# A change to a kernel

A Trainium2 kernel in Tile for eight cores. Each change is traced through the code before it is run; then its result is given, and at the end why.

## The reference

~~~python
import numpy as np
import jax
import jax.numpy as jnp
def _softmax(x, axis=-1):
    return jax.nn.softmax(x, axis=axis)
def _gelu(x):
    return jax.nn.gelu(x, approximate=True)
def _silu(x):
    return jax.nn.silu(x)
def _sigmoid(x):
    return jax.nn.sigmoid(x)
def _layernorm(x, axis=-1, eps=1e-05):
    m = jnp.mean(x, axis=axis, keepdims=True)
    v = jnp.var(x, axis=axis, keepdims=True)
    return (x - m) / jnp.sqrt(v + eps)
def _scatter_add(tgt, idx, src, axis=0):
    return tgt.at[idx].add(src)
def _segment_sum(src, seg, n):
    return jax.ops.segment_sum(src, seg, n)
kernel_name = 'mk_adj_preln_d1_adj_r2_39692c'
def setup_float32(seed: int=0):
    np.random.seed(seed)
    _w = jnp.asarray
    def _rec_inputs():
        import jax
        import jax.numpy as jnp
        _gk = jax.random.key(0)
        x = -0.001547 + 1.001 * jax.random.normal(jax.random.fold_in(_gk, 1), (64, 128, 128), jnp.float32)
        _w = (1.0 + jnp.arange(128, dtype=jnp.float32)) ** (-0.5)
        _w = _w / _w.mean()
        _pij = jnp.clip(0.125 * _w[:, None] * _w[None, :], 0.0, 1.0)
        _a = jax.random.uniform(jax.random.fold_in(_gk, 2), (64, 128, 128)) < _pij
        _a = jnp.logical_or(_a, jnp.swapaxes(_a, -1, -2))
        _a = jnp.logical_or(_a, jnp.eye(128, dtype=bool))
        _af = _a.astype(jnp.float32)
        _af = _af * jax.random.uniform(jax.random.fold_in(_gk, 3), (64, 128, 128), jnp.float32, 0.05, 4.99997)
        adj = _af
        return (x, adj)
    x, adj = _rec_inputs()
    def _L0_gnn_setup():
        import jax, jax.numpy as jnp
        import numpy as np
        B, N, NAB, NF, NG = (8, 128, 128, 128, 64)
        CUTOFF = 5.0
        LN2 = float(np.log(2.0))
        def ssp(x):
            return jax.nn.softplus(x) - LN2
        key = jax.random.key(0)
        ks = jax.random.split(key, 12)
        r = jax.random.normal(ks[0], (B, N, NAB), dtype=jnp.float32)
        e = jax.random.uniform(ks[1], (B, N, N), dtype=jnp.float32) * CUTOFF
        A = (jax.random.uniform(ks[2], (B, N, N)) < 0.3).astype(jnp.float32)
        s = 0.05
        W1 = jax.random.normal(ks[3], (NF, NG), dtype=jnp.float32) * s
        b1 = jnp.zeros((NF,), jnp.float32)
        W2 = jax.random.normal(ks[4], (NF, NF), dtype=jnp.float32) * s
        b2 = jnp.zeros((NF,), jnp.float32)
        Wa = jax.random.normal(ks[5], (NF, NAB), dtype=jnp.float32) * s
        Wd1 = jax.random.normal(ks[6], (NAB, NF), dtype=jnp.float32) * s
        bd1 = jnp.zeros((NAB,), jnp.float32)
        Wd2 = jax.random.normal(ks[7], (NAB, NAB), dtype=jnp.float32) * s
        bd2 = jnp.zeros((NAB,), jnp.float32)
        return {'r': r, 'e': e, 'A': A, 'W1': W1, 'b1': b1, 'W2': W2, 'b2': b2, 'Wa': Wa, 'Wd1': Wd1, 'bd1': bd1, 'Wd2': Wd2, 'bd2': bd2}
    _L0_gnn_all = _L0_gnn_setup()
    _L0_gnn_in = {k: v for k, v in _L0_gnn_all.items() if k in ('W1', 'b1', 'W2', 'b2', 'Wa', 'Wd1', 'bd1', 'Wd2', 'bd2')}
    del _L0_gnn_all
    return {'x': x, 'adj': adj, 'L0_gnn_W1': _L0_gnn_in['W1'], 'L0_gnn_b1': _L0_gnn_in['b1'], 'L0_gnn_W2': _L0_gnn_in['W2'], 'L0_gnn_b2': _L0_gnn_in['b2'], 'L0_gnn_Wa': _L0_gnn_in['Wa'], 'L0_gnn_Wd1': _L0_gnn_in['Wd1'], 'L0_gnn_bd1': _L0_gnn_in['bd1'], 'L0_gnn_Wd2': _L0_gnn_in['Wd2'], 'L0_gnn_bd2': _L0_gnn_in['bd2']}
def reference_float32(x, adj, L0_gnn_W1, L0_gnn_b1, L0_gnn_W2, L0_gnn_b2, L0_gnn_Wa, L0_gnn_Wd1, L0_gnn_bd1, L0_gnn_Wd2, L0_gnn_bd2):
    import jax
    import jax.numpy as jnp
    def _L0_gnn_ref(r, e, A, W1, b1, W2, b2, Wa, Wd1, bd1, Wd2, bd2):
        import jax, jax.numpy as jnp
        import numpy as np
        B, N, NAB, NF, NG = (8, 128, 128, 128, 64)
        CUTOFF = 5.0
        LN2 = float(np.log(2.0))
        def ssp(x):
            return jax.nn.softplus(x) - LN2
        offsets = jnp.linspace(0.0, CUTOFF, NG, dtype=jnp.float32)
        width = offsets[1] - offsets[0]
        coeff = -0.5 / (width * width)
        diff = e[:, :, :, None] - offsets
        g = jnp.exp(coeff * diff * diff)
        h = ssp(jnp.einsum('bijg,fg->bijf', g, W1) + b1)
        Wf = jnp.einsum('bijf,gf->bijg', h, W2) + b2
        rf = jnp.einsum('bjd,fd->bjf', r, Wa)
        Am = A[:, :, :, None]
        Wf = Wf * Am
        y = jnp.einsum('bjf,bijf->bif', rf, Wf * Am)
        y = ssp(jnp.einsum('bif,df->bid', y, Wd1) + bd1)
        y = jnp.einsum('bid,ed->bie', y, Wd2) + bd2
        return y
    h = jnp.maximum(_layernorm(x, axis=-1), 0.0)
    x = x + _L0_gnn_ref(h, adj, adj, L0_gnn_W1, L0_gnn_b1, L0_gnn_W2, L0_gnn_b2, L0_gnn_Wa, L0_gnn_Wd1, L0_gnn_bd1, L0_gnn_Wd2, L0_gnn_bd2)
    return x
_drawn_inputs = setup_float32
def setup_float32(seed=0):
    import zlib
    import numpy as np
    out = dict(_drawn_inputs(seed))
    spreads = {'L0_gnn_b1': (0.0, 0.1),
     'L0_gnn_b2': (0.0, 0.1),
     'L0_gnn_bd1': (0.0, 0.346),
     'L0_gnn_bd2': (0.0, 0.1)}
    factors = {}
    for name, (base, spread) in spreads.items():
        noise = np.random.default_rng([zlib.crc32(name.encode()), seed]).standard_normal(out[name].shape)
        drawn = base * np.exp(spread * noise) if base else spread * noise
        out[name] = jnp.asarray(drawn.astype(out[name].dtype))
    for name, factor in factors.items():
        out[name] = (out[name] * factor).astype(out[name].dtype)
    return out
def setup_inputs():
    return {k: jnp.asarray(v).astype(jnp.bfloat16) for k, v in setup_float32(0).items()}
def reference(**inputs):
    out = reference_float32(**{k: v.astype(jnp.float32) for k, v in inputs.items()})
    return jax.tree.map(lambda v: v.astype(jnp.bfloat16), out)
~~~

## The kernel

This version passes the check below. Parts that the changes do not touch are left out, as marked.

~~~python
import contextlib
import math
import numpy as np
import ml_dtypes
from concourse import mybir
import concourse.bass as bass
AF = mybir.ActivationFunctionType
OP = mybir.AluOpType
BF = mybir.dt.bfloat16
F32 = mybir.dt.float32
I32 = mybir.dt.int32
ET = mybir.EngineType
NB = 8
LN2 = math.log(2.0)
WIDTH = 5.0 / 63.0
GSCALE = math.sqrt(0.5) / WIDTH
MAGIC = 8388608.0
CH = 7
NG = 5
NS = NG * CH
NV = NG * 128
TARGET = 105000
IF_EXTRA = 60000
ZS = (4, (1,))
PHASES = (17,)
HSB = 10
NSBUF = 26
ACT_SQ = ()
class Plan:
    LAT = {"T": 200, "A": 210, "V": 150, "G": 150, "D": 0}
    def __init__(self, rings, target):
        self.ops, self.wr, self.rings, self.target = [], {}, rings, target
        self.users, self.avail = {}, {}
    def arrive(self, tok, t):
        self.avail[tok] = t
    def op(self, engs, fn, rd=(), wr=(), ring=(), mode=None, after=(), extra=0):
        i = len(self.ops)
        deps = {}
        for t in rd:
            for w in self.wr.get(t, ()):
                deps[w] = True
            if t not in self.wr and t not in self.avail:
                raise KeyError(t)
            self.users.setdefault(t, []).append(i)
        for a in after:
            deps.setdefault(a, False)
        for t in wr:
            self.wr.setdefault(t, []).append(i)
            self.users.setdefault(t, []).append(i)
        base = max([self.avail.get(t, 0) for t in rd], default=0)
        for r, t, off in ring:
            if i not in self.users.setdefault(t, []):
                self.users[t].append(i)
        self.ops.append(dict(engs=engs, fn=fn, deps=deps, ring=ring, mode=mode, base=base, extra=extra, i=i))
        return i
    def run(self, ifop):
# ... lines 57 to 76 left out
        def dep_time(i, e):
            t = ops[i]["base"]
            for d, data in ops[i]["deps"].items():
                if not data:
                    t = max(t, start[d])
                elif eng[d] == e:
                    t = max(t, fin[d] + (0 if e == "T" else 110))
                else:
                    t = max(t, fin[d] + self.LAT[eng[d]])
            return t
# ... lines 87 to 102 left out
        while ready:
# ... lines 104 to 136 left out
            else:
                start[i], fin[i], eng[i] = s, s + d, e
                free[e] = s + d
                if e == "A" and ops[i]["mode"]:
                    mode = ops[i]["mode"]
            for r, tok, off in ops[i]["ring"]:
                queue[r].append(tok)
            ready.remove(i)
            for x in succ[i]:
# ... lines 146 to 149 left out
        assert len(order) == n
        order.sort(key=lambda i: (start[i], i))
        self.start, self.fin, self.eng = start, fin, eng
        return order
def input_shard_spec():
    return {
        "x": (("core_a", "core_b", "hbm"), None, None),
        "adj": (("core_a", "core_b", "hbm"), None, None),
    }
def kernel(tc, ins, outs):
# ... lines 160 to 165 left out
    cst_np[:, 0:128] = np.eye(128)
    cst_np[:, 128:256] = (ar[:, None] <= ar[None]) - 256.0 * np.eye(128)
    cst_np[:, 256:384] = ar[:, None] < ar[None]
    cst_np[0, 384:512] = ar
    cst_np[0, 512:768] = -16.0
    ln2_hi = float(np.float32(-LN2).astype(bf))
    cst_np[:, 768:896] = ln2_hi
    cst_np[:, 896:1024] = -LN2 - ln2_hi
    cst_d = nc.inline_tensor(cst_np.astype(bf), name="cst_bf")
    fc_np = np.zeros((128, 8), np.float32)
    fc_np[:, 0:NG] = 16.0 * (7 - 128.0 * np.arange(NG)[None])
    fc_np[:, NG] = -GSCALE * WIDTH * (ar % 64)
    fc_d = nc.inline_tensor(fc_np, name="cst_f32")
    sel_np = np.zeros((128, 2 * CH, 64), np.float32)
    for k in range(2 * CH):
        sel_np[(k // CH) * 8 + k % CH, k, :] = 1.0
    sel_d = nc.inline_tensor(sel_np.reshape(128, 2 * CH * 64).astype(bf), name="cst_sel")
    PARTS = ((0,), (1, 2), (3, 4))
    NSB = NSBUF
    P = Plan({"mm": 2, "z": 3, "y": 1, "key": 6, "gt": 10, "hs": HSB, "o": 6, "zs": 2, "sq": 4, "sq2": 3, "ch": 1, "S": NSB, "r0": 1,
              "rT": 1}, TARGET)
    with (
        tc.sbuf_pool(name="const", bufs=1) as cp,
        tc.sbuf_pool(name="scat", bufs=NSB) as sp,
        tc.sbuf_pool(name="hbuf", bufs=3) as hp,
        tc.psum_pool(name="psA", bufs=2) as psA,
        tc.psum_pool(name="psZ", bufs=3) as psZ,
        tc.psum_pool(name="psY", bufs=1) as psY,
        tc.manual_schedule(engines={ET.PE, ET.Activation, ET.DVE, ET.Pool}),
    ):
        E = {"T": nc.tensor, "A": nc.scalar, "V": nc.vector, "G": nc.gpsimd}
        def copy(e, dst, src):
            (nc.scalar.copy if e == "A" else E[e].tensor_copy)(dst, src)
        warm = cp.tile([128, 1], BF, name="warm")
        nc.vector.memset(warm[:], 0.0)
        ones = cp.tile([128, 128], BF, name="ones")
        nc.vector.memset(ones[:], 1.0)
        adjN = [cp.tile([128, 4, 128], BF, name=f"adjN{gm}") for gm in range(2)]
        cst = cp.tile([128, 384], BF, name="cst")
        cst2 = cp.tile([128, 640], BF, name="cst2")
        fc = cp.tile([128, 8], F32, name="fc")
# ... lines 207 to 209 left out
        nc.sync.dma_start(out=adjN[1][:], in_=adj[4:8].rearrange("b i j -> i b j"))
        nc.scalar.dma_start(out=cst2[:], in_=cst_d[:, 384:1024])
        nc.scalar.activation(warm[:], warm[:], AF.Derivative_Erf)
        xN = cp.tile([128, NB, 128], BF, name="xN")
        nc.sync.dma_start(out=xN[:], in_=x.rearrange("b i j -> i b j"))
        wraw = cp.tile([128, 5, 128], BF, name="wraw")
# ... lines 216 to 219 left out
        sel = cp.tile([128, 2 * CH * 64], BF, name="sel")
        nc.sync.dma_start(out=sel[:], in_=sel_d[:, :])
        bcol = cp.tile([128, 2], BF, name="bcol")
        for n, k in enumerate(("b1", "bd1")):
            nc.sync.dma_start(out=bcol[:, n : n + 1], in_=ins["L0_gnn_" + k].rearrange("(p o) -> p o", o=1))
        brow = cp.tile([1, 2, 128], BF, name="brow")
        for n, k in enumerate(("b2", "bd2")):
            nc.sync.dma_start(out=brow[:, n, :], in_=ins["L0_gnn_" + k].rearrange("(o f) -> o f", o=1))
        xR = cp.tile([128, 2, 512], BF, name="xR")
# ... lines 229 to 231 left out
        )
        for t, v in (("adj0", 2600), ("adj1", 3600), ("cst", 2900), ("fc", 3700), ("xN", 5100), ("cst2", 5600),
                     ("wraw", 6600), ("sel", 8200), ("bcol", 8300), ("brow", 9200), ("xR", 10500)):
            P.arrive(t, v)
        ident = cst[:, 0:128]
        Upm = cst[:, 128:256]
        Ust = cst[:, 256:384]
        rowl = cst2[:, 0:128]
        rowr = cst2[:, 128:384]
        nln2 = (cst2[:, 384:512], cst2[:, 512:640])
        goff = fc[:, 0:NG]
        offb = fc[:, NG : NG + 1]
        iota = cp.tile([128, NV], F32, name="iota")
        X = [cp.tile([128, 4, 256], BF, name=f"X{gm}") for gm in range(2)]
        Pm = [cp.tile([128, NV], BF, name=f"Pm{b}") for b in range(NB)]
        nz = [cp.tile([128, 4, 128], BF, name=f"nz{gm}") for gm in range(2)]
        nch, nm1, nsq, nmid, b16, tot, ovf, sd, vv = (
            cp.tile([128, NB], F32, name=k) for k in ("nch", "nm1", "nsq", "nmid", "b16", "tot", "ovf", "sd", "vv")
        )
        nchb = cp.tile([128, NB], BF, name="nchb")
        rel = cp.tile([128, NB, NG], BF, name="rel")
        novf = cp.tile([128, 1], F32, name="novf")
        keep = cp.tile([128, 1], F32, name="keep")
        novi = cp.tile([128, 1], I32, name="novi")
        st = cp.tile([128, NB, 6], F32, name="st")
        mv = cp.tile([128, NB, 2], F32, name="mv")
        kc = [[cp.tile([128, 4, len(p), 8], F32, name=f"kc{gm}_{n}") for n, p in enumerate(PARTS)] for gm in range(2)]
        Dm = [[cp.tile([128, 4, 128], BF, name=f"Dm{gm}_{g}") for g in range(NG)] for gm in range(2)]
        A2P = [[cp.tile([128, 4, 128], BF, name=f"A2P{gm}_{g}") for g in range(NG)] for gm in range(2)]
        eT = [[cp.tile([128, 4, 128], BF, name=f"eT{gm}_{n}") for n in range(len(PARTS))] for gm in range(2)]
        part_of = {g: (n, p.index(g)) for n, p in enumerate(PARTS) for g in p}
        bc = cp.tile([128, 2], F32, name="bc")
        wT = cp.tile([128, 5, 128], BF, name="wT")
        W1T, W2T, WaT, Wd1T, Wd2T = (wT[:, n, :] for n in range(5))
        brep = cp.tile([128, 2, 128], F32, name="brep")
        xb = cp.tile([128, 2, 4, 128], F32, name="xb")
        iot = xb[:].rearrange("p g k e -> p (g k e)")[:, 0:NV].bitcast(I32)
        rf, rfb, A2T = (
            [cp.tile([128, 4, 128], BF, name=f"{k}{gm}") for gm in range(2)] for k in ("rf", "rfb", "A2T")
        )
        rfP = [[cp.tile([128, 4, 128], BF, name=f"rfP{gm}_{g}") for g in range(NG)] for gm in range(2)]
        yden = cp.tile([128, 2, 512], BF, name="yden")
        every = [cp.tile([128, 8, 512], BF, name="every")] * 2
        mine = [cp.tile([128, 4, 128], BF, name=f"mine{gm}") for gm in range(2)]
        ysb = cp.tile([128, 4, 128], BF, name="ysb")
        sfin = cp.tile([128, 4, 128], BF, name="sfin")
        H = {}
        P.op({"G": 606}, lambda e: nc.gpsimd.iota(iot, pattern=[[1, NV]], base=0, channel_multiplier=0), wr=["iot"])
        P.op({"G": 656, "V": 400}, lambda e: E[e].tensor_copy(iota[:], iot), rd=["iot"], wr=["iota"])
        for gm in range(2):
            for n in range(len(PARTS)):
                P.op({"G": 455}, lambda e, gm=gm, n=n: nc.gpsimd.memset(eT[gm][n][:], 0.0), wr=[f"eT0{gm}{n}"])
        P.op({"G": 125}, lambda e: nc.gpsimd.tensor_copy(bc[:], bcol[:]), rd=["bcol"], wr=["bc"])
        P.op({"G": 881}, lambda e: nc.gpsimd.memset(yden[:], 0.0), wr=["yden"])
        def startup(gm):
            bs = slice(4 * gm, 4 * gm + 4)
            def t_nz(e):
                nc.vector.tensor_scalar(nz[gm][:], adjN[gm][:], 0.0, None, OP.not_equal)
            P.op({"V": 202}, t_nz, [f"adj{gm}"], [f"nz{gm}"])
            def t_dg(e):
                H["dg", gm] = psZ.tile([128, 4], F32, name="dg", tag="z")
                for b4 in range(4):
                    nc.tensor.matmul(
                        H["dg", gm][:, b4 : b4 + 1], nz[gm][:, b4, :], ones[:, 0:1], start=True, stop=True
                    )
            P.op({"T": 110}, t_dg, [f"nz{gm}"], [("dg", gm)], [("z", ("dg", gm), 0)])
            def t_nch(e):
                nc.vector.tensor_scalar(nch[:, bs], H["dg", gm][:], float(CH // 2), 1.0 / CH, OP.add, OP.mult)
                nc.vector.tensor_scalar(nch[:, bs], nch[:, bs], MAGIC, None, OP.add)
                nc.vector.tensor_scalar(nchb[:, bs], nch[:, bs], MAGIC, None, OP.subtract)
            P.op({"V": 470}, t_nch, [("dg", gm)], [f"nchb{gm}"])
            def t_dc(e):
                H["dc", gm] = psA.tile([128, 4, 128], F32, name="dc", tag="mm")
                for b4 in range(4):
                    nc.tensor.matmul(H["dc", gm][:, b4, :], nz[gm][:, b4, :], Upm, start=True, stop=True)
            P.op({"T": 430}, t_dc, [f"nz{gm}", "cst"], [("dc", gm)], [("mm", ("dc", gm), 0)])
            def t_aT(e):
                H["aT", gm] = psA.tile([128, 4, 128], BF, name="aT", tag="mm")
                for b4 in range(4):
                    nc.tensor.transpose(H["aT", gm][:, b4, :], adjN[gm][:, b4, :], ident)
            P.op({"T": 430}, t_aT, [f"adj{gm}", "cst"], [("aT", gm)], [("mm", ("aT", gm), 0)])
            def t_ch(e):
                H["ch", gm] = cp.tile([128, 4, 128], F32, name="ch")
                nc.scalar.activation(H["ch", gm][:], H["dc", gm][:], AF.Copy, bias=MAGIC + 52.0, scale=1.0 / CH)
            P.op({"A": 478}, t_ch, [("dc", gm)], [("ch", gm)], [("ch", ("ch", gm), 0)])
            def t_X0(e):
                copy(e, X[gm][:, :, 0:128], H["aT", gm][:])
            P.op({"A": 478, "V": 331}, t_X0, [("aT", gm)], [f"Xe{gm}"])
            def t_A2T(e):
                if e == "A":
                    nc.scalar.activation(A2T[gm][:], H["aT", gm][:], AF.Square)
                else:
                    E[e].tensor_tensor(A2T[gm][:], X[gm][:, :, 0:128], X[gm][:, :, 0:128], OP.mult)
            P.op({"V": 335, "G": 1107}, t_A2T, [f"Xe{gm}"], [f"A2T{gm}"])
            def t_bps(e):
                t = H["bps", gm] = psZ.tile([128, 2, 4], F32, name="bps", tag="z")
                nc.tensor.matmul(t[:, 0, :], Ust, nchb[:, bs], start=True, stop=True)
                nc.tensor.matmul(t[:, 1, :], ones[:], nchb[:, bs], start=True, stop=True)
            P.op({"T": 60}, t_bps, [f"nchb{gm}", "cst"], [("bps", gm)], [("z", ("bps", gm), 0)])
            def t_n1(e):
                nc.vector.tensor_scalar(nm1[:, bs], nchb[:, bs], -1.0, None, OP.add)
                nc.vector.tensor_tensor(nsq[:, bs], nchb[:, bs], nchb[:, bs], OP.mult)
            P.op({"V": 150}, t_n1, [f"nchb{gm}"], [f"nm1{gm}"])
            def t_mid(e):
                t = H["bps", gm]
                nc.vector.scalar_tensor_tensor(nmid[:, bs], t[:, 0, :], -2.0, nm1[:, bs], OP.mult, OP.subtract)
            P.op({"V": 75}, t_mid, [("bps", gm), f"nm1{gm}"], [f"nmid{gm}"])
            def t_b16(e):
                nc.vector.tensor_scalar(b16[:, bs], H["bps", gm][:, 0, :], 16.0, None, OP.mult)
                nc.vector.tensor_copy(tot[:, bs], H["bps", gm][:, 1, :])
            P.op({"V": 140}, t_b16, [("bps", gm)], [f"b16{gm}"])
            def t_rel(e):
                nc.vector.tensor_tensor(
                    rel[:, bs, :], b16[:, bs].unsqueeze(2).to_broadcast([128, 4, NG]),
                    goff.unsqueeze(1).to_broadcast([128, 4, NG]), OP.add,
                )
            P.op({"V": 85}, t_rel, [f"b16{gm}", "fc"], [f"rel{gm}"])
            def t_ord1(e):
                nc.vector.tensor_scalar(H["ch", gm][:], H["ch", gm][:], MAGIC, 9.0, OP.subtract, OP.mult)
            P.op({"V": 335}, t_ord1, [("ch", gm)], [("ch9", gm)])
            def t_ord2(e):
                nc.vector.tensor_tensor(X[gm][:, :, 128:256], H["ch", gm][:], H["dc", gm][:], OP.add)
            P.op({"V": 602}, t_ord2, [("ch9", gm), ("ch", gm), ("dc", gm)], [f"Xw{gm}"])
            for lo, hi, da, dv in ((0, 128, 293, 163), (128, NV, 613, 263)):
                for b in range(4 * gm, 4 * gm + 4):
                    def t_sq(e, b=b, lo=lo, hi=hi):
                        t = H["sq", b, lo] = cp.tile([128, hi - lo], BF, name=f"sq{min(lo, 1)}", bufs=3 if lo else 4)
                        nc.scalar.activation(t[:], iota[:, lo:hi], AF.Square, bias=nmid[:, b : b + 1], scale=2.0)
                    rg = "sq" if lo == 0 else "sq2"
                    P.op({"A": da}, t_sq, ["iota", f"nmid{gm}"], [("sq", b, lo)], [(rg, ("sq", b, lo), 0)])
                    def t_hot(e, b=b, lo=lo, hi=hi):
                        nc.vector.tensor_scalar(
                            Pm[b][:, lo:hi], H["sq", b, lo][:], nsq[:, b : b + 1], None, OP.is_lt
                        )
                    P.op({"V": dv}, t_hot, [("sq", b, lo), f"nm1{gm}"], [f"Pm{b}{lo}"])
        startup(0)
        startup(1)
        def t_ovf(e):
            nc.vector.tensor_scalar(ovf[:], tot[:], NV + 0.5, None, OP.is_gt, OP.add, accum_out=novf[:])
            nc.vector.tensor_scalar(keep[:], novf[:], 0.5, None, OP.is_lt)
            nc.vector.tensor_copy(novi[:], novf[:])
        P.op({"V": 460}, t_ovf, ["b160", "b161"], ["ovf"])
        for b in range(NB):
            P.op({"V": 202}, lambda e, b=b: nc.vector.bn_stats(st[:, b, :], xN[:, b, :]), ["xN"], [f"st{b}"])
            P.op({"V": 75}, lambda e, b=b: nc.vector.bn_aggr(mv[:, b, :], st[:, b, :]), [f"st{b}"], [f"mv{b}"])
        half = cp.tile([128, NB], F32, name="half")
        P.op({"G": 50}, lambda e: nc.gpsimd.memset(half[:], -0.5), wr=["half"])
        P.op({"V": 73}, lambda e: nc.vector.tensor_scalar(vv[:], mv[:, :, 1], 1e-5, None, OP.add),
             [f"mv{b}" for b in range(NB)], ["vv"])
        P.op({"G": 1619}, lambda e: nc.gpsimd.tensor_tensor(sd[:], vv[:], half[:], OP.pow), ["vv", "half"], ["sd"])
        def t_w(e):
            H["wps"] = psZ.tile([128, 5, 128], BF, name="wps", tag="z")
            for n in range(5):
                nc.tensor.transpose(H["wps"][:, n, :], wraw[:, n, :], ident)
        P.op({"T": 330}, t_w, ["wraw", "cst"], ["wps"], [("z", "wps", 0)])
        def t_w1(e):
            nc.scalar.activation(wT[:, 0, :], H["wps"][:, 0, :], AF.Copy, scale=math.sqrt(math.pi) / 2.0)
        P.op({"A": 158}, t_w1, ["wps"], ["W1"])
        P.op({"A": 478, "V": 331}, lambda e: copy(e, wT[:, 1:5, :], H["wps"][:, 1:5, :]), ["wps"], ["W"])
        def t_bpp(e):
            bpp = H["bpp"] = psZ.tile([128, 2, 128], F32, name="bpp", tag="z")
            for n, wt in enumerate((W2T, Wd2T)):
                nc.tensor.matmul(bpp[:, n, :], nln2[0], wt, start=True, stop=False)
                nc.tensor.matmul(bpp[:, n, :], nln2[1], wt, start=False, stop=False)
                nc.tensor.matmul(bpp[:, n, :], ones[0:1, :], brow[0:1, n, :], start=False, stop=True)
        P.op({"T": 600}, t_bpp, ["W", "brow", "cst2"], ["bpp"], [("z", "bpp", 0)])
        P.op({"A": 264, "V": 331}, lambda e: copy(e, brep[:], H["bpp"][:]), ["bpp"], ["brep"])
        for gm in range(2):
            bs = slice(4 * gm, 4 * gm + 4)
            def t_norm(e, gm=gm):
                t = H["r0", gm] = cp.tile([128, 4, 128], BF, name="r0", bufs=1)
                for b4 in range(4):
                    b = 4 * gm + b4
                    nc.vector.tensor_scalar(
                        t[:, b4, :], xN[:, b, :], mv[:, b, 0:1], sd[:, b : b + 1], OP.subtract, OP.mult
                    )
            P.op({"V": 410}, t_norm, ["xN", "sd"] + [f"mv{b}" for b in range(NB)], [("r0", gm)], [("r0", ("r0", gm), 0)])
            def t_rT(e, gm=gm):
                t = H["ptx", gm] = psZ.tile([128, 4, 128], BF, name="ptx", tag="z")
                for b4 in range(4):
                    nc.tensor.transpose(t[:, b4, :], H["r0", gm][:, b4, :], ident)
            P.op({"T": 264}, t_rT, [("r0", gm)], [("ptx", gm)], [("z", ("ptx", gm), 0)])
            def t_relu(e, gm=gm):
                t = H["rT", gm] = cp.tile([128, 4, 128], BF, name="rT", bufs=1)
                if e == "A":
                    nc.scalar.activation(t[:], H["ptx", gm][:], AF.Relu)
                else:
                    nc.vector.tensor_scalar(t[:], H["ptx", gm][:], 0.0, None, OP.max)
            P.op({"A": 478, "V": 331}, t_relu, [("ptx", gm)], [("rT", gm)], [("rT", ("rT", gm), 0)])
            def t_prf(e, gm=gm):
                t = H["prf", gm] = psZ.tile([128, 4, 128], F32, name="prf", tag="z")
                for b4 in range(4):
                    nc.tensor.matmul(t[:, b4, :], H["rT", gm][:, b4, :], WaT, start=True, stop=True)
            P.op({"T": 264}, t_prf, [("rT", gm), "W"], [("prf", gm)], [("z", ("prf", gm), 0)])
            P.op({"A": 478, "V": 598}, lambda e, gm=gm: copy(e, rf[gm][:], H["prf", gm][:]), [("prf", gm)], [f"rf{gm}"])
            def t_rfb(e, gm=gm):
                E[e].tensor_tensor(
                    rfb[gm][:], rf[gm][:], brep[:, 0, :].unsqueeze(1).to_broadcast([128, 4, 128]), OP.mult
                )
            P.op({"V": 602, "G": 1107}, t_rfb, [f"rf{gm}", "brep"], [f"rfb{gm}"])
            def t_xb(e, gm=gm):
                E[e].tensor_tensor(
                    xb[:, gm], xR[:, gm].rearrange("p (k e) -> p k e", k=4),
                    brep[:, 1, :].unsqueeze(1).to_broadcast([128, 4, 128]), OP.add,
                )
            P.op({"V": 602, "G": 1107}, t_xb, ["xR", "brep"], [f"xb{gm}"])
        def dense(gm, yd, pd, z):
            gd, hd = (mine[k][:].rearrange("p k e -> p (k e)") for k in range(2))
            od = ysb
            with tc.For_i(0, 128) as pp:
# ... lines 442 to 446 left out
                nc.tensor.matmul(pd[:, 1, :], W1T[0:64, :], gd[0:64, :], start=True, stop=True)
                nc.scalar.activation(hd, pd[:, 1, :], AF.Softplus, bias=bc[:, 0:1])
                for b4 in range(4):
                    nc.tensor.matmul(z[:, b4, :], hd[:, 128 * b4 : 128 * b4 + 128], W2T, start=True, stop=True)
                nc.vector.tensor_tensor(od[:], z[:], rf[gm][:], OP.mult)
                for b4 in range(4):
                    nc.tensor.matmul(yd[:, b4, i], od[:, b4, :], A2T[gm][:, b4, i], start=True, stop=True)
# ... lines 454 to 456 left out
            nc.vector.tensor_copy(yv, z[:])
            nc.vector.tensor_tensor(yv, yd[:], yv, OP.add)
        def t_if(e):
            flag = nc.values_load(novi[0:1, 0:1], min_val=0, max_val=NB)
            with tc.If(flag > 0):
                yd = psY.tile([128, 4, 128], F32, name="yd", tag="y")
                pd = psA.tile([128, 2, 512], F32, name="pd", tag="mm")
                z = psZ.tile([128, 4, 128], F32, name="zd", tag="z")
                for gm in range(2):
                    dense(gm, yd, pd, z)
        def gather(gm, g):
            n, gi = part_of[g]
            lo = 0 if g == 0 else 128
            for bp in range(2):
                bs = slice(2 * bp, 2 * bp + 2)
                key, pg = ("key", gm, g, bp), ("pg", gm, g, bp)
                def views(t):
                    return t[:].rearrange("p b i -> p (b i)").bitcast(BF).rearrange("p (b i t) -> p b i t", b=2, t=2)
                def t_pg(e, bp=bp, pg=pg):
                    t = H[pg] = psZ.tile([128, 2, 2, 128], F32, name="pg", tag="z")
                    pm = [Pm[4 * gm + 2 * bp + bb][:, 128 * g : 128 * g + 128] for bb in range(2)]
                    for bb in range(2):
                        nc.tensor.matmul(
                            t[:, :, bb, :], pm[bb], X[gm][:, 2 * bp + bb, :].rearrange("p (k i) -> p k i", k=2),
                            start=bb == 0, stop=False,
                        )
                    for bb in range(2):
                        b = 4 * gm + 2 * bp + bb
                        nc.tensor.matmul(
                            t[:, 1, bb, :], pm[bb], rel[:, b, g : g + 1].to_broadcast([128, 128]),
                            start=False, stop=False,
                        )
                    nc.tensor.matmul(t[:, 1], rowl, rowr, start=False, stop=True)
                b0 = 4 * gm + 2 * bp
                P.op({"T": 600}, t_pg, [f"Xe{gm}", f"Xw{gm}", f"rel{gm}", "cst2", f"Pm{b0}{lo}", f"Pm{b0 + 1}{lo}"],
                     [pg], [("z", pg, 0)])
                def t_key(e, key=key, pg=pg):
                    t = H[key] = cp.tile([128, 2, 128], F32, name="key", bufs=6)
                    nc.vector.tensor_scalar(
                        t[:].bitcast(I32), H[pg][:, 1].bitcast(I32), -2147483648, None, OP.bitwise_or
                    )
                P.op({"V": 331}, t_key, [pg], [("k0", key)], [("key", key, 0)])
                def t_low(e, key=key, pg=pg):
                    copy(e, views(H[key])[:, :, :, 0], H[pg][:, 0])
                P.op({"A": 264}, t_low, [("k0", key), pg], [key])
                def t_sq(e, key=key, pg=pg, bs=bs):
                    kv = views(H[key])
                    if e == "A":
                        nc.scalar.activation(A2P[gm][g][:, bs, :], H[pg][:, 0], AF.Square)
                    else:
                        E[e].tensor_tensor(A2P[gm][g][:, bs, :], kv[:, :, :, 0], kv[:, :, :, 0], OP.mult)
                if (gm, g, bp) in ACT_SQ:
                    P.op({"A": 264}, t_sq, [pg], [f"A2P{gm}{g}"])
                else:
                    P.op({"V": 331, "G": 681}, t_sq, [key], [f"A2P{gm}{g}"])
                for bb in range(2):
                    def t_max(e, key=key, bp=bp, bb=bb):
                        nc.vector.max(kc[gm][n][:, 2 * bp + bb, gi, :], H[key][:, bb, :])
                    P.op({"V": 202}, t_max, [key], [f"kc{gm}{n}"])
                def t_dm(e, key=key, bs=bs):
                    copy(e, Dm[gm][g][:, bs, :], views(H[key])[:, :, :, 1])
                P.op({"V": 331, "G": 336, "A": 264}, t_dm, [key], [f"Dm{gm}{g}"])
        def etrans(gm, n):
            m = 8 * len(PARTS[n])
            def t_pt(e):
                t = H["pt", gm, n] = psZ.tile([m, 4, 128], BF, name="pt", tag="z")
                for b4 in range(4):
                    ev = kc[gm][n][:, b4].rearrange("p g s -> p (g s)").bitcast(BF)
                    nc.tensor.transpose(t[:, b4, :], ev.rearrange("p (s t) -> p s t", t=2)[:, :, 0], ident)
            P.op({"T": 264}, t_pt, [f"kc{gm}{n}"], [("pt", gm, n)], [("z", ("pt", gm, n), 0)])
            P.op({"A": 478, "V": 331}, lambda e: copy(e, eT[gm][n][0:m], H["pt", gm, n][:]),
                 [("pt", gm, n), f"eT0{gm}{n}"], [f"eT{gm}{n}"])
        def gather_rf(gm, g):
            lo = 0 if g == 0 else 128
            def t_pf(e):
                t = H["pf", gm, g] = psZ.tile([128, 4, 128], F32, name="pf", tag="z")
                for b4 in range(4):
                    nc.tensor.matmul(
                        t[:, b4, :], Pm[4 * gm + b4][:, 128 * g : 128 * g + 128], rf[gm][:, b4, :],
                        start=True, stop=True,
                    )
            P.op({"T": 264}, t_pf, [f"rf{gm}"] + [f"Pm{4 * gm + b4}{lo}" for b4 in range(4)], [("pf", gm, g)],
                 [("z", ("pf", gm, g), 0)])
            P.op({"A": 478, "V": 598}, lambda e: copy(e, rfP[gm][g][:], H["pf", gm, g][:]), [("pf", gm, g)],
                 [f"rfP{gm}{g}"])
        for gm in range(2):
            for n, p in enumerate(PARTS):
                for g in p:
# ... lines 545 to 548 left out
        def part_units(gm):
            u = []
            for n, p in enumerate(PARTS):
                u += [((gm, n, s), (gm, n, s + 1)) for s in range(0, len(p) * CH - 1, 2)]
            return u
        cross = [((0, 0, CH - 1), (1, 0, CH - 1))]
        u1 = part_units(1)
        units = part_units(0) + cross + u1
        NU = len(units)
        def slot_of(t):
            gm, n, s = t
            return gm, PARTS[n][s // CH], s % CH
        last = {}
        def chain(kind, i):
            a = [last[kind]] if kind in last else []
            last[kind] = i
            return a
        def unit_group(us, phase):
            key = ("gt", us[0])
            def t_pa(e):
                t = H["pa", us[0]] = psA.tile([128, 2, 512], F32, name="pa", tag="mm")
                for d, u in enumerate(us):
                    (ga, na, sa), (gb, nb, sb) = units[u]
                    if ga == gb:
# ... lines 573 to 575 left out
                        )
                    else:
                        for h, (gg, nn, ss) in enumerate(units[u]):
                            nc.tensor.matmul(
# ... lines 580 to 587 left out
            def t_g(e):
                t = H[key] = cp.tile([128, 2, 512], BF, name="gt", bufs=10)
                nc.scalar.activation(
                    t[:, 0 : len(us), :], H["pa", us[0]][:, 0 : len(us), :], AF.Derivative_Erf, bias=offb, scale=GSCALE
                )
            return P.op({"A": 144 + 427 * len(us)}, t_g, [("pa", us[0]), "fc"], [key], [("gt", key, 0)],
                        mode="erf", after=phase)
        def expand(us, phase):
            gk = ("gt", us[0])
            def t_ph(e):
                for u in us:
                    H["ph", u] = psA.tile([128, 2, 512], F32, name="ph", tag="mm")
                for d, u in enumerate(us):
                    for h in range(2):
                        sl = slice(64 * h, 64 * h + 64)
                        nc.tensor.matmul(H["ph", u][:, h, :], W1T[sl, :], H[gk][sl, d, :], start=True, stop=True)
# ... lines 604 to 607 left out
            for u in us:
                def t_sp(e, u=u):
                    H["hs", u] = hp.tile([128, 2, 512], BF, name="hs", bufs=HSB)
                    nc.scalar.activation(H["hs", u][:], H["ph", u][:], AF.Softplus, bias=bc[:, 0:1])
# ... lines 612 to 614 left out
        def slot(u, h):
# ... lines 616 to 618 left out
            def t_eq(e):
                H["S", t] = sp.tile([128, 4, 128], BF, name="S")
                nc.vector.tensor_scalar(H["S", t][:], Dm[gm][g][:], -1.0 - s, None, OP.is_equal)
# ... lines 622 to 624 left out
            def t_mul(e):
                E[e].tensor_tensor(H["S", t][:], H["S", t][:], A2P[gm][g][:], OP.mult)
            P.op({"V": 335, "G": 1107}, t_mul, [("eq", t), f"A2P{gm}{g}"], [("S", t)])
            def t_z(e):
                H[zt] = psZ.tile([128, 4, 128], F32, name="z", tag="z")
                for b4 in range(4):
                    nc.tensor.matmul(
                        H[zt][:, b4, :], H["hs", u][:, h, 128 * b4 : 128 * b4 + 128], W2T, start=True, stop=True
                    )
            i = P.op({"T": 264}, t_z, [("hs", u), "W", f"rfP{gm}{g}"], [zt], [("z", zt, 0)], after=[last["z"]] if "z" in last else [])
            last["z"] = i
            oc = [last["o"]] if "o" in last else []
            if (2 * u + h) % ZS[0] in ZS[1]:
                def t_zs(e):
                    H["zs", t] = hp.tile([128, 4, 128], BF, name="zs", bufs=2)
                    nc.scalar.copy(H["zs", t][:], H[zt][:])
                P.op({"A": 478}, t_zs, [zt], [("zs", t)], [("zs", ("zs", t), 0)])
                def t_o(e):
                    H[ot] = hp.tile([128, 4, 128], BF, name="o", bufs=6)
                    nc.vector.tensor_tensor(H[ot][:], H["zs", t][:], rfP[gm][g][:], OP.mult)
                P.op({"V": 335}, t_o, [("zs", t), f"rfP{gm}{g}"], [ot], [("o", ot, 0)], after=oc)
            else:
                def t_o(e):
                    H[ot] = hp.tile([128, 4, 128], BF, name="o", bufs=6)
                    nc.vector.tensor_tensor(H[ot][:], H[zt][:], rfP[gm][g][:], OP.mult)
                P.op({"V": 602}, t_o, [zt, f"rfP{gm}{g}"], [ot], [("o", ot, 0)], after=oc)
            last["o"] = len(P.ops) - 1
            def t_y(e):
                if ("y", gm) not in H:
                    y = H["y", gm] = psY.tile([128, 4, 128], F32, name="yps", tag="y")
                    for b4 in range(4):
                        nc.tensor.matmul(y[:, b4, :], rfb[gm][:, b4, :], A2T[gm][:, b4, :], start=b4 == 0, stop=False)
                    H["cnt", gm] = 0
                H["cnt", gm] += 1
                for b4 in range(4):
                    nc.tensor.matmul(
                        H["y", gm][:, b4, :], H[ot][:, b4, :], H["S", t][:, b4, :],
                        start=False, stop=H["cnt", gm] == NS and b4 == 3,
                    )
            first = gm not in ycount
            ycount[gm] = ycount.get(gm, 0) + 1
            i = P.op({"T": 528 if first else 264}, t_y, [ot, ("S", t)] + ([f"rfb{gm}", f"A2T{gm}"] + [("ysb", 0)] * gm if first else []),
                     [("y", gm)], [("y", ("y", gm), 0)] if first else [],
                     after=[last[("y", gm)]] if ("y", gm) in last else [])
            last[("y", gm)] = i
        ycount = {}
        def finish(gm):
            def t_ysb(e):
                nc.vector.scalar_tensor_tensor(
                    ysb[:], H["y", gm][:], keep[:], yden[:, gm, :].rearrange("p (b i) -> p b i", b=4),
                    OP.mult, OP.add,
                )
            P.op({"V": 663}, t_ysb, [("y", gm), "IF"], [("ysb", gm)])
            def t_y1(e):
                H["y1", gm] = psZ.tile([128, 4, 128], F32, name="y1", tag="z")
                nc.tensor.matmul(H["y1", gm][:], Wd1T, ysb[:], start=True, stop=True)
            P.op({"T": 262}, t_y1, [("ysb", gm)], [("y1", gm)], [("z", ("y1", gm), 0)])
            def t_s(e):
                nc.scalar.activation(sfin[:], H["y1", gm][:], AF.Softplus, bias=bc[:, 1:2])
            P.op({"A": 571}, t_s, [("y1", gm), "bc"], [("s", gm)], mode="sp", after=erfs[-1])
            def t_y2(e):
                y2 = H["y2", gm] = psZ.tile([128, 4, 128], F32, name="y2", tag="z")
                sv = sfin[:].rearrange("p b (i k) -> p b i k", k=4)
                for k in range(4):
                    for b4 in range(4):
                        nc.tensor.matmul(
                            y2[32 * b4 : 32 * b4 + 32, k, :], sv[:, b4, :, k], Wd2T,
                            start=True, stop=True, tile_position=(0, 32 * b4),
                        )
            P.op({"T": 500}, t_y2, [("s", gm)], [("y2", gm)], [("z", ("y2", gm), 0)])
            def t_mine(e):
                nc.vector.tensor_tensor(mine[gm][:], H["y2", gm][:], xb[:, gm], OP.add)
            P.op({"V": 602}, t_mine, [("y2", gm), f"xb{gm}"], [("mine", gm)])
            def t_send(e):
                with tc.collective(replica_groups=[list(range(8))], shared_outs=[every[gm][:]], sems=1) as cc:
                    (recv,) = cc.sems
                    cc.remote_dma_broadcast_einops(
                        every[gm][:], mine[gm][:].rearrange("p k e -> p (k e)"), remote_sem=recv,
                        repeat="R p f -> S p R f",
                    )
                    cc.wait_inc(recv, 16, acquire=[every[gm][:]])
                nc.sync.dma_start(
                    out=out.rearrange("(r g b) (i k) e -> g (b i) r (k e)", r=8, g=2, k=4)[gm], in_=every[gm][:]
                )
            P.op({"G": 1500}, t_send, [("mine", gm)], [("sent", gm)], extra=(18000, 9000)[gm])
        rds = ["ovf", "W", "W1", "bc", "fc", "yden", "adj0", "adj1"]
        rds += [f"{k}{gm}" for k in ("rf", "rfb", "A2T") for gm in range(2)]
        ifop = P.op({"T": 0}, t_if, rds, ["IF"], [("mm", "IFm", 0), ("z", "IFz", 0), ("y", "IFy", 0)], extra=IF_EXTRA)
        erfs, sps = [], []
        lo = 0
        for np_, cut in enumerate(PHASES + (NU,)):
            prev = sps[-1] if sps else []
            pairs = [list(range(a, min(a + 2, cut))) for a in range(lo, cut, 2)]
            erfs.append([unit_group(us, prev) for us in pairs])
            sps.append([i for us in pairs for i in expand(us, erfs[-1])])
            lo = cut
        for u in range(NU):
            for h, t in enumerate(units[u]):
# ... lines 723 to 730 left out
~~~

## The check

Each version is built for the chip and then run in the instruction-level simulator with its race detector on. The run must end, and the outputs must be finite and agree with the reference within bounds. A version can fail by a data race, a semaphore race, a deadlock, NaN or inf, wrong values, a read of memory that it has not written, or a refusal by the build. The simulator fills memory that was never written with NaN and refuses most reads of bytes that still belong to an earlier tile. Tile gives a tile its slot at its first write; tiles of one tag take their slots in the order in which the code first writes them, while other ready work may be reordered; a deadlock over slots is found when the kernel is built. The race detector takes semaphore waits and drains, with what follows from them, as order. Queue order serves between TensorE's matmuls and transposes, except in the row-tile case below; on another engine it does not order a compute instruction's write after an earlier compute instruction's read, whatever the distance. It also counts as data races, when nothing orders them, two engines on one PSUM bank and 32-partition quadrant, reads included; two matmuls from different row tiles of one tiling mode into one bank and quadrant; and two Pool instructions in which different Q7 cores both read or both write the same 16 partitions, the cores being counted from each operand's start partition. A wait on an engine's compute instruction covers its earlier compute instructions. Most reads of SBUF or PSUM bytes last written under another tensor's name are refused, padding included.

## Change 1, to the kernel above

~~~diff
--- before.py
+++ after.py
@@ -182,7 +182,7 @@
     sel_d = nc.inline_tensor(sel_np.reshape(128, 2 * CH * 64).astype(bf), name="cst_sel")
     PARTS = ((0,), (1, 2), (3, 4))
     NSB = NSBUF
-    P = Plan({"mm": 2, "z": 3, "y": 1, "key": 6, "gt": 10, "hs": HSB, "o": 6, "zs": 2, "sq": 4, "sq2": 3, "ch": 1, "S": NSB, "r0": 1,
+    P = Plan({"mm": 2, "z": 3, "y": 1, "key": 6, "gt": 10, "hs": HSB, "o": 6, "zs": 2, "sq": 2, "sq2": 2, "ch": 1, "S": NSB, "r0": 1,
               "rT": 1}, TARGET)
     with (
         tc.sbuf_pool(name="const", bufs=1) as cp,
@@ -243,10 +243,11 @@
         offb = fc[:, NG : NG + 1]
         iota = cp.tile([128, NV], F32, name="iota")
         X = [cp.tile([128, 4, 256], BF, name=f"X{gm}") for gm in range(2)]
-        Pm = [cp.tile([128, NV], BF, name=f"Pm{b}") for b in range(NB)]
+        PmP = [[cp.tile([128, 2, NV], BF, name=f"Pm{gm}_{bp}") for bp in range(2)] for gm in range(2)]
+        Pm = [PmP[b // 4][b % 4 // 2][:, b % 2, :] for b in range(NB)]
         nz = [cp.tile([128, 4, 128], BF, name=f"nz{gm}") for gm in range(2)]
-        nch, nm1, nsq, nmid, b16, tot, ovf, sd, vv = (
-            cp.tile([128, NB], F32, name=k) for k in ("nch", "nm1", "nsq", "nmid", "b16", "tot", "ovf", "sd", "vv")
+        nch, nm1, rn2, nmid, b16, tot, ovf, sd, vv = (
+            cp.tile([128, NB], F32, name=k) for k in ("nch", "nm1", "rn2", "nmid", "b16", "tot", "ovf", "sd", "vv")
         )
         nchb = cp.tile([128, NB], BF, name="nchb")
         rel = cp.tile([128, NB, NG], BF, name="rel")
@@ -295,11 +296,14 @@
                         H["dg", gm][:, b4 : b4 + 1], nz[gm][:, b4, :], ones[:, 0:1], start=True, stop=True
                     )
             P.op({"T": 110}, t_dg, [f"nz{gm}"], [("dg", gm)], [("z", ("dg", gm), 0)])
-            def t_nch(e):
-                nc.vector.tensor_scalar(nch[:, bs], H["dg", gm][:], float(CH // 2), 1.0 / CH, OP.add, OP.mult)
-                nc.vector.tensor_scalar(nch[:, bs], nch[:, bs], MAGIC, None, OP.add)
-                nc.vector.tensor_scalar(nchb[:, bs], nch[:, bs], MAGIC, None, OP.subtract)
-            P.op({"V": 470}, t_nch, [("dg", gm)], [f"nchb{gm}"])
+            def tiny(fn, rd, wr, d=73):
+                P.op({"V": d}, lambda e: fn(), rd, wr)
+            tiny(lambda: nc.vector.tensor_scalar(
+                nch[:, bs], H["dg", gm][:], float(CH // 2), 1.0 / CH, OP.add, OP.mult), [("dg", gm)], [f"nch1{gm}"])
+            tiny(lambda: nc.vector.tensor_scalar(nch[:, bs], nch[:, bs], MAGIC, None, OP.add),
+                 [f"nch1{gm}"], [f"nch2{gm}"])
+            tiny(lambda: nc.vector.tensor_scalar(nchb[:, bs], nch[:, bs], MAGIC, None, OP.subtract),
+                 [f"nch2{gm}"], [f"nchb{gm}"])
             def t_dc(e):
                 H["dc", gm] = psA.tile([128, 4, 128], F32, name="dc", tag="mm")
                 for b4 in range(4):
@@ -328,18 +332,18 @@
                 nc.tensor.matmul(t[:, 0, :], Ust, nchb[:, bs], start=True, stop=True)
                 nc.tensor.matmul(t[:, 1, :], ones[:], nchb[:, bs], start=True, stop=True)
             P.op({"T": 60}, t_bps, [f"nchb{gm}", "cst"], [("bps", gm)], [("z", ("bps", gm), 0)])
-            def t_n1(e):
-                nc.vector.tensor_scalar(nm1[:, bs], nchb[:, bs], -1.0, None, OP.add)
-                nc.vector.tensor_tensor(nsq[:, bs], nchb[:, bs], nchb[:, bs], OP.mult)
-            P.op({"V": 150}, t_n1, [f"nchb{gm}"], [f"nm1{gm}"])
+            tiny(lambda: nc.vector.tensor_scalar(nm1[:, bs], nchb[:, bs], -1.0, None, OP.add), [f"nchb{gm}"], [f"nm1{gm}"])
+            tiny(lambda: nc.vector.tensor_scalar(rn2[:, bs], nchb[:, bs], 0.5, 0.5, OP.mult, OP.max), [f"nchb{gm}"], [f"rn{gm}"])
+            tiny(lambda: nc.vector.reciprocal(rn2[:, bs], rn2[:, bs]), [f"rn{gm}"], [f"rn2{gm}"], 130)
             def t_mid(e):
                 t = H["bps", gm]
                 nc.vector.scalar_tensor_tensor(nmid[:, bs], t[:, 0, :], -2.0, nm1[:, bs], OP.mult, OP.subtract)
-            P.op({"V": 75}, t_mid, [("bps", gm), f"nm1{gm}"], [f"nmid{gm}"])
-            def t_b16(e):
-                nc.vector.tensor_scalar(b16[:, bs], H["bps", gm][:, 0, :], 16.0, None, OP.mult)
-                nc.vector.tensor_copy(tot[:, bs], H["bps", gm][:, 1, :])
-            P.op({"V": 140}, t_b16, [("bps", gm)], [f"b16{gm}"])
+            P.op({"V": 75}, t_mid, [("bps", gm), f"nm1{gm}"], [f"mid{gm}"])
+            tiny(lambda: nc.vector.tensor_tensor(nmid[:, bs], nmid[:, bs], rn2[:, bs], OP.mult),
+                 [f"mid{gm}", f"rn2{gm}"], [f"nmid{gm}"])
+            tiny(lambda: nc.vector.tensor_scalar(b16[:, bs], H["bps", gm][:, 0, :], 16.0, None, OP.mult),
+                 [("bps", gm)], [f"b16{gm}"])
+            tiny(lambda: nc.vector.tensor_copy(tot[:, bs], H["bps", gm][:, 1, :]), [("bps", gm)], [f"tot{gm}"])
             def t_rel(e):
                 nc.vector.tensor_tensor(
                     rel[:, bs, :], b16[:, bs].unsqueeze(2).to_broadcast([128, 4, NG]),
@@ -352,25 +356,34 @@
             def t_ord2(e):
                 nc.vector.tensor_tensor(X[gm][:, :, 128:256], H["ch", gm][:], H["dc", gm][:], OP.add)
             P.op({"V": 602}, t_ord2, [("ch9", gm), ("ch", gm), ("dc", gm)], [f"Xw{gm}"])
-            for lo, hi, da, dv in ((0, 128, 293, 163), (128, NV, 613, 263)):
-                for b in range(4 * gm, 4 * gm + 4):
-                    def t_sq(e, b=b, lo=lo, hi=hi):
-                        t = H["sq", b, lo] = cp.tile([128, hi - lo], BF, name=f"sq{min(lo, 1)}", bufs=3 if lo else 4)
-                        nc.scalar.activation(t[:], iota[:, lo:hi], AF.Square, bias=nmid[:, b : b + 1], scale=2.0)
-                    rg = "sq" if lo == 0 else "sq2"
-                    P.op({"A": da}, t_sq, ["iota", f"nmid{gm}"], [("sq", b, lo)], [(rg, ("sq", b, lo), 0)])
-                    def t_hot(e, b=b, lo=lo, hi=hi):
+            for lo, hi, da, dv in ((0, 128, 293, 136), (128, NV, 613, 336)):
+                for bp in range(2):
+                    for bb in range(2):
+                        def t_sq(e, bp=bp, bb=bb, lo=lo, hi=hi):
+                            b = 4 * gm + 2 * bp + bb
+                            if bb == 0:
+                                H["sq", gm, bp, lo] = cp.tile(
+                                    [128, 2, hi - lo], BF, name=f"sq{min(lo, 1)}", bufs=2
+                                )
+                            nc.scalar.activation(
+                                H["sq", gm, bp, lo][:, bb, :], iota[:, lo:hi], AF.Square,
+                                bias=nmid[:, b : b + 1], scale=rn2[:, b : b + 1],
+                            )
+                        rg = "sq" if lo == 0 else "sq2"
+                        tok = ("sq", gm, bp, lo)
+                        P.op({"A": da}, t_sq, ["iota", f"nmid{gm}", f"rn2{gm}"] + [(tok, 0)] * bb, [tok, (tok, bb)],
+                             [(rg, tok, 0)] if bb == 0 else [])
+                    def t_hot(e, bp=bp, lo=lo, hi=hi):
                         nc.vector.tensor_scalar(
-                            Pm[b][:, lo:hi], H["sq", b, lo][:], nsq[:, b : b + 1], None, OP.is_lt
+                            PmP[gm][bp][:, :, lo:hi], H["sq", gm, bp, lo][:], 1.0, None, OP.is_lt
                         )
-                    P.op({"V": dv}, t_hot, [("sq", b, lo), f"nm1{gm}"], [f"Pm{b}{lo}"])
+                    P.op({"V": dv}, t_hot, [("sq", gm, bp, lo)], [f"Pm{gm}{bp}{lo}"])
         startup(0)
         startup(1)
-        def t_ovf(e):
-            nc.vector.tensor_scalar(ovf[:], tot[:], NV + 0.5, None, OP.is_gt, OP.add, accum_out=novf[:])
-            nc.vector.tensor_scalar(keep[:], novf[:], 0.5, None, OP.is_lt)
-            nc.vector.tensor_copy(novi[:], novf[:])
-        P.op({"V": 460}, t_ovf, ["b160", "b161"], ["ovf"])
+        P.op({"V": 73}, lambda e: nc.vector.tensor_scalar(
+            ovf[:], tot[:], NV + 0.5, None, OP.is_gt, OP.add, accum_out=novf[:]), ["tot0", "tot1"], ["novf"])
+        P.op({"V": 69}, lambda e: nc.vector.tensor_scalar(keep[:], novf[:], 0.5, None, OP.is_lt), ["novf"], ["keep"])
+        P.op({"V": 69}, lambda e: nc.vector.tensor_copy(novi[:], novf[:]), ["novf"], ["ovf"])
         for b in range(NB):
             P.op({"V": 202}, lambda e, b=b: nc.vector.bn_stats(st[:, b, :], xN[:, b, :]), ["xN"], [f"st{b}"])
             P.op({"V": 75}, lambda e, b=b: nc.vector.bn_aggr(mv[:, b, :], st[:, b, :]), [f"st{b}"], [f"mv{b}"])
@@ -487,8 +500,7 @@
                             start=False, stop=False,
                         )
                     nc.tensor.matmul(t[:, 1], rowl, rowr, start=False, stop=True)
-                b0 = 4 * gm + 2 * bp
-                P.op({"T": 600}, t_pg, [f"Xe{gm}", f"Xw{gm}", f"rel{gm}", "cst2", f"Pm{b0}{lo}", f"Pm{b0 + 1}{lo}"],
+                P.op({"T": 600}, t_pg, [f"Xe{gm}", f"Xw{gm}", f"rel{gm}", "cst2", f"Pm{gm}{bp}{lo}"],
                      [pg], [("z", pg, 0)])
                 def t_key(e, key=key, pg=pg):
                     t = H[key] = cp.tile([128, 2, 128], F32, name="key", bufs=6)
@@ -535,7 +547,7 @@
                         t[:, b4, :], Pm[4 * gm + b4][:, 128 * g : 128 * g + 128], rf[gm][:, b4, :],
                         start=True, stop=True,
                     )
-            P.op({"T": 264}, t_pf, [f"rf{gm}"] + [f"Pm{4 * gm + b4}{lo}" for b4 in range(4)], [("pf", gm, g)],
+            P.op({"T": 264}, t_pf, [f"rf{gm}", f"Pm{gm}0{lo}", f"Pm{gm}1{lo}"], [("pf", gm, g)],
                  [("z", ("pf", gm, g), 0)])
             P.op({"A": 478, "V": 598}, lambda e: copy(e, rfP[gm][g][:], H["pf", gm, g][:]), [("pf", gm, g)],
                  [f"rfP{gm}{g}"])
@@ -674,7 +686,7 @@
                     ysb[:], H["y", gm][:], keep[:], yden[:, gm, :].rearrange("p (b i) -> p b i", b=4),
                     OP.mult, OP.add,
                 )
-            P.op({"V": 663}, t_ysb, [("y", gm), "IF"], [("ysb", gm)])
+            P.op({"V": 663}, t_ysb, [("y", gm), "IF", "keep"], [("ysb", gm)])
             def t_y1(e):
                 H["y1", gm] = psZ.tile([128, 4, 128], F32, name="y1", tag="z")
                 nc.tensor.matmul(H["y1", gm][:], Wd1T, ysb[:], start=True, stop=True)
~~~

### Trace

1. The diff, hunk by hunk.
   - Plan: rings "sq" 4 to 2 and "sq2" 3 to 2.
   - Tiles: eight `Pm{b}` become four `PmP[gm][bp]` of [128, 2, 640] BF, with `Pm[b]` a view. `nsq` goes and `rn2` [128, 8] F32 comes.
   - `t_nch` is split into three `tiny` ops.
   - `t_n1` is split. `nsq` is replaced by `rn2` (scale, max, reciprocal), `nmid` gets an extra multiply by `rn2`, and `t_b16` is split into b16 and tot.
   - `t_sq`/`t_hot` become paired tiles [128, 2, hi-lo] with `bufs=2`, scale `rn2`, threshold 1.0.
   - `t_ovf` is split into novf, keep and ovf.
   - `t_pg` and `t_pf` wait on the new Pm tokens, and `t_ysb` adds "keep".

2. Rings. For lo=0, `cp.tile([128, 2, hi - lo], BF, name="sq0", bufs=2)` is made at bb=0 only, four times in all (gm 0 and 1, bp 0 and 1). The plan books `(rg, tok, 0)` at bb=0 only, again four times, against 2 slots. Is the slot of the first pair free for the third tile? Its readers are registered under `tok` by `t_hot`, so both sides count alike. Can bb=1 run before the tile exists? `[(tok, 0)] * bb` makes it read the token that bb=0 writes. Can `t_hot` run after only one half? It reads `tok`, and `wr` lists two writers for `tok`, so it depends on both. The ring closes there.

3. Space. The old sq tiles take 4·256 + 3·1024 = 4096 bytes per partition; the new take 2·512 + 2·2048 = 5120. Pm stays at 8·1280 = 4·2560 = 10240. The growth is 1 KiB, so no sum is needed.

4. Shapes. `PmP[gm][bp][:, :, lo:hi]` is [128, 2, 128] or [128, 2, 512], the same as the sq tile. `Pm[b]` for b=6 is PmP[1][1][:, 0, :], [128, 640]; `t_pg` with gm=1, bp=1, bb=0 takes Pm[6], whose writer has token `Pm11{lo}`. That is the token `t_pg` now names. For `t_pf`, `Pm{gm}0{lo}` and `Pm{gm}1{lo}` cover all four b4. No half of a Pm tile is read unwritten: groups g=1..4 read columns 128 to 639, written with lo=128.

5. Operands. `nc.vector.reciprocal` runs on SBUF F32, which the vector engine can do. Activation `scale=rn2[:, b : b + 1]` is a [128,1] pointer operand; the Trainium skill on ScalarE allows scale and bias both as per-partition pointers. Can the reciprocal see zero? Its input is max(0.5·n, 0.5), at least 0.5, so no infinity arises even at n=0.

6. Order of the small ops on one engine. The reciprocal reads and writes `rn2` in place, as the multiply does `nmid`; each chain carries tokens (`rn` to `rn2`, `mid` to `nmid`). Tile records the real accesses and sets the semaphores, so the short same-engine read-after-write distance that the skill warns of on VectorE is covered. `bps` has three readers, each naming `("bps", gm)`, so its z slot stays held till the last.

7. The split of `t_ovf`. `novi` is written under "ovf", which `rds` of the If op contains. `keep` is read by `t_ysb`, which now lists "keep". What `dense` does in its left-out lines is unseen, though it is traced inside an op after "ovf". Nothing printed reads `keep` or `novi` earlier.

8. Now the arithmetic of the one-hot. Before: `AF.Square, bias=nmid, scale=2.0` with `nmid = -2·base - (n - 1)` gives (2v - 2·base - (n-1))², compared with n². With v - base = 0 and n-1, the root is ±(n-1), inside; with -1 and n it is ±(n+1), outside. So slots base to base+n-1 are selected.

9. After: the threshold is 1.0, so the argument must be (2v - 2·base - (n-1))/n. The scale is `rn2` = 1/max(0.5·n, 0.5) = 2/n for n ≥ 1, which fits 2v/n. The bias should then be (-2·base - (n-1))/n. Is it? `t_mid` is context and still reads `t[:, 0, :], -2.0, nm1[:, bs], OP.mult, OP.subtract`, and `nm1` is still `nchb - 1.0`, so mid = -2·base - (n-1). Then `nmid * rn2` = (-4·base - 2(n-1))/n. That is twice the bias wanted.

10. Could another factor of two hide in `base` or `iota`? `Ust` is `ar[:, None] < ar[None]`, entries 1, so `t[:, 0, :]` is the plain exclusive count; `rel` uses the same value as 16·base. `iota` comes from pattern `[[1, NV]]` and is copied without scale. ScalarE computes func(scale·in + bias), the scale touching the input only. Nothing halves the bias.

11. By hand. Row with base=0, n=2: scale 1, bias (0-1)·1 = -1; v=0 gives 1, not below 1.0, v=1 gives 0. Only slot 1 is chosen where 0 and 1 are wanted. Row with base=10, n=1: scale 2, bias -20·2 = -40; v=10 gives 400, and v=20 gives 0. The row lands in slot 20. Row with base=300, n=5: scale 0.4, bias (-604)·0.4 = -241.6, centre v=604 instead of 302. A row of base beyond about 320 has its centre past 639 and vanishes. Only a row with base=0, n=1 is right.

12. Does it heal later? `rel` = 16·base + goff and `rowl`/`rowr` (-16 times the slot) tie the ordinal in the key to the true slot, so a misplaced row's ordinal is off by multiples of 16 and `is_equal` against -1-s mostly misses. The chunk's messages are lost from y. `tot` is unchanged, so the overflow fallback is not taken on this account; `keep` stays as it was. The b2 part through `rfb` and the residual x remain right.

13. Could it turn into NaN? Slots' centres advance by n+n' with widths n, so no slot takes two rows; empty slots gather zeros, and keys stay finite multiples up to about ten thousand. Every Pm column is written. Softplus and Derivative_Erf see finite values. The left-out lines of `expand`, `t_pa` and `slot` are not guessed at.

14. Weighing. No printed line points to an unordered access, a slot cycle or an illegal operand. The doubled bias is certain on every schedule and removes most edge contributions, leaving a finite output. One doubt remains: the message term is modest beside x, so the bounds would have to be loose to miss it. The forecast is wrong values.

Verdict before the run: it gives wrong values (chance of passing: 4 in 100).

### Result

The version gave wrong values.

~~~text
AssertionError: relative error 2.848992e+00 > 2e-2
assert 2.8489917983440542 < 0.02
~~~

## Trying a fix

Steps 9 and 11 found this fault: the relative error 2.848992e+00, over the bound 2e-2, comes from `nmid` being twice the wanted bias. A repair must supply one factor of one half; the added multiply by `rn2` can carry it, leaving `t_mid` and the activation's scale alone.

~~~diff
--- before.py
+++ after.py
@@ -340,5 +340,5 @@
                 nc.vector.scalar_tensor_tensor(nmid[:, bs], t[:, 0, :], -2.0, nm1[:, bs], OP.mult, OP.subtract)
             P.op({"V": 75}, t_mid, [("bps", gm), f"nm1{gm}"], [f"mid{gm}"])
-            tiny(lambda: nc.vector.tensor_tensor(nmid[:, bs], nmid[:, bs], rn2[:, bs], OP.mult),
+            tiny(lambda: nc.vector.scalar_tensor_tensor(nmid[:, bs], nmid[:, bs], 0.5, rn2[:, bs], OP.mult, OP.mult),
                  [f"mid{gm}", f"rn2{gm}"], [f"nmid{gm}"])
             tiny(lambda: nc.vector.tensor_scalar(b16[:, bs], H["bps", gm][:, 0, :], 16.0, None, OP.mult),
~~~

The argument becomes (2v - 2·base - (n-1))/n, so wanted slots give at most (n-1)/n and the nearest others (n+1)/n. For n up to 19 the squares stay clear of 1.0 even in bfloat16, and n=0 gives exactly 1, which is rejected. Halving is exact, and no access, slot or byte is added. The remaining risk is a second fault hidden behind the wrong values, for instance in the paired tiles, but the trace's counts make that small. Chance of passing: 92 in 100.

The patched version passed the check.

The pass confirms that one factor of one half in the `nmid` product was all this check lacked; the patched version was not run on a chip. The patch cures the fault and gives up nothing: the paired tiles, the split small ops and the single threshold remain. The try's words on n=0 are too narrow: the square is then 1 only at slots base - 1 and base and larger elsewhere, so every slot is rejected all the same. The try's worry about a second hidden fault did not come true in this check.

## Why change 1 failed

The rule that decides is func(scale·in + bias), from the Trainium skill on ScalarE: the bias is added after the scaling, so dividing the tested quantity by n requires the undoubled input's factor 2/n on the scale and only 1/n on a bias that already holds -2·base. Before the change, the literal `scale=2.0`, the undivided bias and the `nsq` threshold agreed. The same instructions on a chip would compute the same wrong bias, so it would be harmed too (not run).

The trace in hindsight. The forecast was right. Step 9 decided it, and step 10 rightly excluded a compensating factor in `Ust` or `iota`; the hand examples of step 11 recount correctly.

One premise does not hold: step 14 calls the message term modest beside x, yet `t_sp` takes Softplus without the -LN2, which `t_bpp` puts into `brep` and so into `rfb`. Lost messages leave that offset uncancelled, so what step 12 calls the b2 part is right only together with the messages.

Step 12's "mostly misses" and step 13's finiteness partly depend on left-out lines of `slot`, `t_pa` and `expand`. The failing run settles step 14's doubt whether the bounds would notice. The pass of the patched version, which leaves the rings, tokens and tiles as they were, agrees with steps 2 to 7, where no slot, order or operand fault was found.

To carry over. When a comparison is normalised by a per-row factor, expand scale, bias and threshold separately and check that a factor of two already inside the bias is not applied again by the new multiplier; try one row with a non-zero base.
